# A change to a kernel

A Trainium2 kernel in raw Bass. Each change is traced through the code before it is run; then its result is given, and at the end why.

## The inputs

From the reference program:

~~~python
kernel_name = 'mk_gnn_preln_d1_gnn_r8_b86b4c'
_drawn_inputs = setup_inputs
def setup_inputs(seed: int=0):
    np.random.seed(seed)
    _w = jnp.asarray
    def _rec_inputs():
        import jax
        import jax.numpy as jnp
        _gk = jax.random.key(seed)
        x = -0.000202 + 1 * jax.random.normal(jax.random.fold_in(_gk, 1), (12500, 64), jnp.float32)
        src = jax.random.randint(jax.random.fold_in(_gk, 2), (400000,), 0, 12500, jnp.int32)
        dst = jax.random.randint(jax.random.fold_in(_gk, 3), (400000,), 0, 12500, jnp.int32)
        _o = jnp.argsort(dst, stable=True)
        src = src[_o]
        dst = dst[_o]
        return (x, src, dst)
    x, src, dst = _rec_inputs()
    def _L0_gnn_setup():
        import jax, jax.numpy as jnp
        import numpy as np
        N = 12500
        E = 150000
        D = 64
        L = 3
        key = jax.random.key(seed)
        ks = jax.random.split(key, 8)
        s = 1.0 / np.float32(np.sqrt(D))
        x = jax.random.normal(ks[0], (N, D), jnp.float32)
        edge_index = jax.random.randint(ks[1], (2, E), 0, N, dtype=jnp.int32)
        W1 = jax.random.normal(ks[2], (L, D, D), jnp.float32) * s
        b1 = jnp.zeros((L, D), jnp.float32)
        W2 = jax.random.normal(ks[3], (L, D, D), jnp.float32) * s
        b2 = jnp.zeros((L, D), jnp.float32)
        Wf = jax.random.normal(ks[4], (D, D), jnp.float32) * s
        bf = jnp.zeros((D,), jnp.float32)
        return {'x': x, 'edge_index': edge_index, 'W1': W1, 'b1': b1, 'W2': W2, 'b2': b2, 'Wf': Wf, 'bf': bf}
    _L0_gnn_all = _L0_gnn_setup()
    _L0_gnn_in = {k: v for k, v in _L0_gnn_all.items() if k in ('W1', 'b1', 'W2', 'b2', 'Wf', 'bf')}
    del _L0_gnn_all
    return {'x': x, 'src': src, 'dst': dst, 'L0_gnn_W1': _L0_gnn_in['W1'], 'L0_gnn_b1': _L0_gnn_in['b1'], 'L0_gnn_W2': _L0_gnn_in['W2'], 'L0_gnn_b2': _L0_gnn_in['b2'], 'L0_gnn_Wf': _L0_gnn_in['Wf'], 'L0_gnn_bf': _L0_gnn_in['bf']}
def setup_inputs(seed=0):
    import zlib
    import numpy as np
    out = dict(_drawn_inputs(seed))
    spreads = {'L0_gnn_b1': (0.0, 0.1), 'L0_gnn_b2': (0.0, 0.1), 'L0_gnn_bf': (0.0, 2.0)}
    factors = {'x': 119.276}
    for name, (base, spread) in spreads.items():
        noise = np.random.default_rng([zlib.crc32(name.encode()), seed]).standard_normal(out[name].shape)
        drawn = base * np.exp(spread * noise) if base else spread * noise
        out[name] = jnp.asarray(drawn.astype(out[name].dtype))
    for name, factor in factors.items():
        out[name] = (out[name] * factor).astype(out[name].dtype)
    return out
~~~

## The kernel

This version passes the check below. Parts that the changes do not touch are left out, as marked.

~~~python
from contextlib import ExitStack
import numpy as np
import concourse.bass as bass
from concourse import mybir
from concourse.alu_op_type import AluOpType as ALU
F32, F16, F8 = mybir.dt.float32, mybir.dt.float16, mybir.dt.float8e4
I32, U16, U8 = mybir.dt.int32, mybir.dt.uint16, mybir.dt.uint8
ACT = mybir.ActivationFunctionType
AX = mybir.AxisListType
ds = bass.ds
P = 128
N, D, L, E = 12500, 64, 3, 400000
KT = -(-N // P)
NP = KT * P
TAIL = N - (KT - 1) * P
GN = 4
HALF = NP // 2
HALF_T = KT // 2
HI = P // GN
LO = HALF // HI
TG = P // GN
MAIN, OVER = 128, 64
WIN = MAIN + OVER
GRAN = 16
ROWS = E // GRAN
FAN = 32
TOP = -(-ROWS // FAN)
LAST_START = ROWS - WIN // GRAN
WT = -(-KT * TG // P)
PAIRS = TG // 2
TRIO = 3
WAVE = 4
MAINS = 2 * WAVE
WKEYS = WAVE * TRIO
BATCH = 2
KINDS = 3
KEYS = KINDS * PAIRS * TRIO
NIBBLE = 16
COUNT_UNIT = 2.0 ** -9
LO_BITS = 9
PK = 100
PC = E // PK
ROUND = 12582912.0
BIG = 1 << 24
HOTS = 4
PSLOTS = 3
BUILD = KT // 2
TB = PAIRS // BATCH
IB = 2 * TB
TW = PAIRS // WAVE
IW = 2 * TW
WB = WAVE // BATCH
KEEP_LAG = 2
WITH = LO + 2
NB = 448
SBB = 4
SBC = NB * SBB
SBH = SBC // 2
SBT = SBC // P
SB = NP // SBC
CK = 7
CH = KT // CK
RING = 4
WIDE = 2
SLOT_LOADS = [len(range(s, CH, RING)) for s in range(RING)]
ORDER = [c for c in range(CH) if c % SB < SB - 1] + [SB - 1, CH - 1]
EARLY = CH - 2
EARLY_PEAKS = 2 * (SB - 1)
SCALED = 2.0 ** 10
SCALED_LIMIT = 2.0 ** 15
EPS = 1e-5
LN_SUM_TO_MEAN = 1.0 / D
def gnn_kernel(nc, x, src, dst, W1, b1, W2, b2, Wf, bf, out):
    ctx = ExitStack()
    with ctx:
        def sb(name, shape, dt):
            return ctx.enter_context(nc.sbuf_tensor(name, shape, dt))
        def sem(name):
            return ctx.enter_context(nc.semaphore(name))
        def scratch(name, shape, dt):
            return nc.dram_tensor(name, shape, dt, kind="Internal").ap()
# ... lines 82 to 90 left out
        hT = sb("hT", [P, NP], F32)
        msg = sb("msg", [P, KT, D], F32)
        parts = sb("parts", [P, KT, P], F16)
# ... lines 94 to 101 left out
        ident16 = sb("ident16", [P, P], F16)
        ones = sb("ones", [P, P], F32)
        ones16 = sb("ones16", [P, 2], F16)
        iota = sb("iota", [P, LO], F16)
        node_i = sb("node_i", [P, WT], I32)
        node = sb("node", [P, WT], F32)
        node_hi = sb("node_hi", [P, WT], F32)
        cnt = sb("cnt", [P, WT], F32)
        row = sb("row", [P, WT], F32)
        row_i = sb("row_i", [P, WT], I32)
# ... lines 112 to 119 left out
        ARENA = 95232
        arena = sb("arena", [P, ARENA], U8)
        def view(at, shape, dt, rows=P):
            size = {F32: 4, I32: 4, F16: 2, U8: 1}[dt]
            n = size * int(np.prod(shape))
            assert at % 4 == 0 and at + n <= ARENA
            v = arena[0:rows, at:at + n].bitcast(dt)
            if len(shape) == 2:
                v = v.rearrange("p (a b) -> p a b", a=shape[0])
            if len(shape) == 3:
                v = v.rearrange("p (a b c) -> p a b c", a=shape[0], b=shape[1])
            return v, at + n
        dst_t, at = view(0, [PC], I32, PK)
        src_t, at = view(at, [PC], I32, PK)
        pa, at = view(at, [PC], F32, PK)
        pb, at = view(at, [PC], F32, PK)
        pc, at = view(at, [PC], I32, PK)
        firsts, at = view(at, [ROWS // PK], I32, PK)
        first_i, at = view(at, [TOP], I32, 1)
        first_f, at = view(at, [TOP], F32, 1)
        keys, at = view(0, [4 * WT, KEYS], F16)
        win, end = view(at, [WT, WIN], I32)
        win_row, end = view(end, [WT, WIN], I32)
        win_rowf = win_row.bitcast(F32)
        fan, end = view(end, [WT, FAN], I32)
        fan_f, _ = view(at, [WT, FAN], F32)
        compare, _ = view(at, [TOP], F32)
        col_key, end = view(ARENA - 2 * KINDS * WT * 2 * P, [WT, 2 * P], F16)
        row_key, end = view(end, [WT, 2 * P], F16)
        weight, end = view(end, [WT, 2 * P], F16)
        assert end <= ARENA
        hot_c, at = view(at, [HOTS, WKEYS, WITH], F16)
        hot_r, at = view(at, [HOTS, WKEYS, P], F16)
        stage, at = view(at, [2 * TG, LO], U8)
        key_now = sb("key_now", [P, 2, KEYS, 2], F16)
# ... lines 155 to 157 left out
        row_edges, _ = view(ARENA - 2 * BUILD * IB * 2 * BATCH, [BUILD * IB, 2 * BATCH], F16)
        ring, at = view(0, [RING, CK * SBH], U8)
        spread, at = view(at, [WIDE, 2, CK * SBH], U8)
        zP, at = view(at, [SBC], F32)
        U, at = view(at, [SBC], F32, D)
        hN, at = view(at, [SBC], F32, D)
        V, at = view(at, [SBC], F32, D)
        x_t, at = view(at, [SBT, D], F32)
        out_t, at = view(at, [SBT, D], F32)
        tile_h, at = view(0, [D], F32)
        tile_agg, at = view(at, [D], F32)
        tile_x, at = view(at, [D], F32)
        tile_z, at = view(at, [D], F32)
        tile_hn, at = view(at, [D], F32)
        tile_m, at = view(at, [D], F32)
        zT_g, at = view(at, [P], F32, D)
        uT_g, at = view(at, [P], F32, D)
        hT_g, at = view(at, [P], F32, D)
        vT_g, at = view(at, [P], F32, D)
        e_dst, at = view(at, [1], I32)
        e_src, at = view(at, [1], I32)
        e_to, at = view(at, [1], I32)
        e_srcf, at = view(at, [1], F32)
        e_seen, at = view(at, [1], F32)
        e_msg, at = view(at, [D], F32)
        e_agg, at = view(at, [D], F32)
        e_diag, at = view(at, [P], F32)
        e_same, at = view(at, [P], F32)
        e_before, at = view(at, [P], F32)
        below, at = view(at, [P], F32)
        ps = ctx.enter_context(nc.psum_tensor("ps", [P, 8, 512], F32))
        s = {n: sem(n) for n in (
            "dst_loaded", "src_loaded", "x_loaded", "weights_loaded", "constants_made", "pad_made", "x_padded",
            "firsts_made", "firsts_stored", "tops_loaded", "tops_cast", "tops_spread",
            "packed_made", "packed_stored", "rows_found", "fans_gathered", "starts_found", "windows_gathered",
            "vector_chain", "variance_made", "root_made", "h0_made", "h0_stored", "h0_turned", "h0_kept", "h_zeroed",
            "keys_made", "keys_turned", "keys_kept", "keys_copied", "overs_copied", "rows_made", "hots_made", "overs_weighted", "inverses_made", "batch_multiplied", "batch_kept",
            "counts_stored_0", "counts_stored_1",
            "h_copied", "hidden0_done", "hidden0_kept", "message0_done", "message_kept",
            "peak_found", "peak_made", "peak_shared", "scale_made", "upper_made", "parts_made",
# ... lines 198 to 202 left out
            "tensor", "scalar", "vector", "loaded", "stored", "zeros_made", "agg_cleared", "below_made")}
        es = [{n: sem(f"edges_{n}_{l}") for n in (
            "dst_loaded", "src_loaded", "messages", "sums", "vector", "tensor", "added")} for l in range(L)]
        counts_loaded = [sem(f"counts_loaded_{r}") for r in range(RING)]
        counts_stored = [s["counts_stored_0"], s["counts_stored_1"]]
        chain = [0]
        def link(ins, eng):
            chain[0] += 1
            ins.then_inc(s["vector_chain"], 1)
            eng.wait_ge(s["vector_chain"], chain[0])
        passed = {e: sem(f"waits_passed_{e}") for e in ("sync", "scalar", "tensor", "gpsimd")}
        def wait_alone(eng, semaphore, value):
            eng.wait_ge(semaphore, value)
            if not isinstance(value, int):
                eng.sem_inc(passed[{"SP": "sync", "Activation": "scalar", "PE": "tensor", "Pool": "gpsimd"}[eng.engine.name]], 1)
        TILE_SIGNALS = {"tensor": [3] + [6] * (L - 1) + [4], "scalar": [2] + [4] * (L - 1) + [3],
                        "vector": [2] + [3] * (L - 1) + [3], "loaded": [16] + [32] * (L - 1) + [48],
                        "stored": [16] + [32] * (L - 1) + [16]}
        EDGE_CHUNKS = E // P
        def tiles_before(kind, l, t):
            each = TILE_SIGNALS[kind]
            return t * each[l + 1] + KT * sum(each[:l + 1])
        def general(eng, tile, edges):
            eng.wait_ge(s["verdict"], 1)
            fine = eng.value_load(good_i[0:1, 0:1], min_val=0, max_val=1)
            with eng.If(fine < 1):
                for l in range(-1, L):
                    if tile is not None:
                        with eng.Fori(0, KT - 1) as i:
                            tile(l, i)
                        tile(l, KT - 1)
                    if edges is not None and l < L - 1:
                        edges(l + 1)
        block = ctx.enter_context(nc.Block())
        @block.sync
        def _(sp):
            sp.dma_start(dst_t, dst.rearrange("(p c) -> p c", p=PK)).then_inc(s["dst_loaded"], 16)
            sp.dma_start(src_t, src.rearrange("(p c) -> p c", p=PK)).then_inc(s["src_loaded"], 16)
            weights = [(W1s[0:D], W1.rearrange("l k m -> k l m")), (W1s[D:P], W1.rearrange("l k m -> k l m")),
                       (W2s[:], W2.rearrange("l k m -> k l m")), (Wfs[:], Wf), (b1s[:], b1.rearrange("l d -> d l")),
# ... lines 243 to 259 left out
            sp.wait_ge(s["h0_made"], 1)
            sp.dma_start(h0_dram.rearrange("(k p) d -> p k d", p=P), msg[:]).then_inc(s["h0_stored"], 16)
            with sp.Fori(0, BUILD) as i:
                for u in range(2):
                    wait_alone(sp, s["batch_kept"], i * IB + (u + 1) * TB)
                    sp.dma_start(counts_dram[ds(i * 2 + u, 1)].rearrange("k g p n -> p (k g) n"),
                                 stage[:, u * TG:(u + 1) * TG, :]).then_inc(counts_stored[u], 16)
            sp.wait_ge(counts_stored[0], 16 * BUILD)
            sp.wait_ge(counts_stored[1], 16 * BUILD)
            def load_stretch(sbase, l, first):
                g = sbase + l * SB
                for c in range(CH):
                    r = c % RING
# ... lines 273 to 327 left out
            def edges(l):
                sp.wait_ge(gs["stored"], tiles_before("stored", l, 0))
                sp.wait_ge(gs["zeros_made"], 1)
                sp.dma_start(agg_dram.rearrange("(k p) d -> p k d", p=P), msg[:]).then_inc(gs["agg_cleared"], 16)
                sp.wait_ge(gs["agg_cleared"], 16 * (l + 1))
                with sp.Fori(0, EDGE_CHUNKS) as c:
                    sp.dma_start(e_dst, dst[ds(c * P, P)].unsqueeze(1)).then_inc(es[l]["dst_loaded"], 16)
                    sp.dma_start(e_src, src[ds(c * P, P)].unsqueeze(1)).then_inc(es[l]["src_loaded"], 16)
                    wait_alone(sp, es[l]["added"], c * 16 + 16)
            general(sp, tile, edges)
        @block.gpsimd
        def _(pool):
            nc.gpsimd.memset(msg[:, KT - 1, :], 0.0).then_inc(s["x_padded"], 1)
            pool.wait_ge(s["x_padded"], 1)
            pool.dma_start(msg[:, 0:KT - 1, :], x[0:(KT - 1) * P, :].rearrange("(k p) d -> p k d", p=P)).then_inc(
                s["x_loaded"], 16)
            pool.dma_start(msg[0:TAIL, KT - 1, :], x[(KT - 1) * P:N, :]).then_inc(s["x_loaded"], 16)
            nc.gpsimd.memset(pad_i[:], BIG).then_inc(s["pad_made"], 1)
            nc.gpsimd.memset(ones16[:], 1.0).then_inc(s["constants_made"], 1)
            nc.gpsimd.memset(ones[:], 1.0).then_inc(s["constants_made"], 1)
            nc.gpsimd.iota(iota[:], pattern=[[1, LO]], base=0, channel_multiplier=0,
                           allow_small_or_imprecise_dtypes=True).then_inc(s["constants_made"], 1)
            nc.gpsimd.iota(node_i[:], pattern=[[GN * P, WT]], base=0, channel_multiplier=GN).then_inc(
                s["constants_made"], 1)
            pool.wait_ge(s["constants_made"], 4)
            nc.gpsimd.affine_select(out=ident[:], in_=ones[:], compare_op=ALU.is_equal, fill=0.0, base=0,
                                    pattern=[[-1, P]], channel_multiplier=1).then_inc(s["constants_made"], 1)
            pool.wait_ge(s["constants_made"], 5)
            nc.gpsimd.tensor_copy(ident16[:], ident[:]).then_inc(s["constants_made"], 1)
            pool.wait_ge(s["constants_made"], 6)
            nc.gpsimd.memset(hT[D:P, :], 0.0).then_inc(s["h_zeroed"], 1)
            pool.wait_ge(s["h_zeroed"], 1)
            pool.wait_ge(s["rows_found"], 1)
            pool.wait_ge(s["firsts_stored"], 32)
            for t in range(WT):
                pool.indirect_dma_start(fan[:, t, :], None, firsts_dram.rearrange("(r f) -> r f", f=FAN),
                                        bass.IndirectOffsetOnAxis(ap=row_i[:, t:t + 1], axis=0)).then_inc(
                    s["fans_gathered"], 16)
            pool.wait_ge(s["starts_found"], 1)
            pool.wait_ge(s["packed_stored"], 16)
            for t in range(WT):
                pool.indirect_dma_start(win[:, t, :], None, packed_dram.rearrange("(r f) -> r f", f=GRAN),
                                        bass.IndirectOffsetOnAxis(ap=start_i[:, t:t + 1], axis=0)).then_inc(
                    s["windows_gathered"], 16)
            pool.wait_ge(s["h0_kept"], -(-KT // 4))
            pool.wait_ge(s["keys_kept"], WT)
            def copy_keys(i, u, first):
                if not first:
                    pool.wait_ge(s["hots_made"], ((i - 1) * 2 + u + 1) * TW)
                tile_keys = keys[:, ds(i * 2 + u, 1), :].rearrange("p a k -> p (a k)")
                nc.gpsimd.tensor_copy(key_now[:, u, :, :], tile_keys.unsqueeze(2).to_broadcast([P, KEYS, 2])).then_inc(
                    s["keys_copied"], 1)
                if not first:
                    pool.wait_ge(s["overs_weighted"], ((i - 1) * 2 + u + 1) * TB)
                weights = tile_keys[:, 2 * PAIRS * TRIO:].rearrange("p (b c) -> p b c", c=WKEYS)[:, :, MAINS:WKEYS]
                nc.gpsimd.tensor_copy(over_weight[:, u, :, :], weights).then_inc(s["overs_copied"], 1)
            def prepare(i, first):
                if not first:
                    pool.wait_ge(s["hidden0_done"], i)
                nc.gpsimd.tensor_copy(hS[:], hT[0:D, ds(i * 2 * P, 2 * P)]).then_inc(s["h_copied"], 1)
                for q in range(IW):
                    u, slot = q // TW, q % HOTS
                    if q % TW == 0:
                        wait_alone(pool, s["keys_copied"], i * 2 + u + 1)
                    if not first or q >= HOTS:
                        wait_alone(pool, s["batch_multiplied"], i * IB + (q - HOTS + 1) * WB)
# ... lines 394 to 422 left out
            def edges(l):
                if l == 0:
                    nc.gpsimd.affine_select(out=below, in_=ones[:], compare_op=ALU.is_gt, fill=0.0, base=0,
                                            pattern=[[-1, P]], channel_multiplier=1).then_inc(gs["below_made"], 1)
                with pool.Fori(0, EDGE_CHUNKS) as c:
                    wait_alone(pool, es[l]["dst_loaded"], c * 16 + 16)
                    pool.indirect_dma_start(e_msg, None, m_dram, bass.IndirectOffsetOnAxis(ap=e_dst, axis=0)).then_inc(
                        es[l]["messages"], 16)
                    wait_alone(pool, es[l]["src_loaded"], c * 16 + 16)
                    pool.indirect_dma_start(e_agg, None, agg_dram, bass.IndirectOffsetOnAxis(ap=e_src, axis=0)).then_inc(
                        es[l]["sums"], 16)
                    wait_alone(pool, es[l]["vector"], c * 7 + 7)
                    pool.indirect_dma_start(agg_dram, bass.IndirectOffsetOnAxis(ap=e_to, axis=0), e_agg, None,
                                            bounds_check=NP - 1, oob_is_err=False).then_inc(es[l]["added"], 16)
            general(pool, None, edges)
        @block.vector
        def _(dve):
            v = nc.vector
            dve.wait_ge(s["dst_loaded"], 16)
            v.tensor_copy(firsts, dst_t.rearrange("p (c g) -> p c g", g=GRAN)[:, :, 0]).then_inc(s["firsts_made"], 1)
            dve.wait_ge(s["src_loaded"], 16)
            link(v.tensor_scalar(pa, src_t, 1.0 / LO, -0.5 + 1.0 / 1024, ALU.mult, ALU.add), dve)
            link(v.tensor_scalar(pb, pa, ROUND, ROUND, ALU.add, ALU.subtract), dve)
            link(v.scalar_tensor_tensor(pc, pb, -float(LO), src_t, ALU.mult, ALU.add), dve)
            link(v.tensor_scalar(pa, src_t, float(HALF), HI - 0.5, ALU.is_ge, ALU.mult), dve)
            link(v.tensor_tensor(pb, pb, pa, ALU.subtract), dve)
            link(v.scalar_tensor_tensor(pa, dst_t, float(HI), pb, ALU.mult, ALU.add), dve)
            link(v.tensor_scalar(dst_t, pa, float(1 << LO_BITS), None, ALU.mult), dve)
            v.tensor_tensor(pc, dst_t, pc, ALU.bitwise_or).then_inc(s["packed_made"], 1)
            dve.wait_ge(s["constants_made"], 4)
            link(v.tensor_copy(node[:], node_i[:]), dve)
            link(v.tensor_scalar(node_hi[:], node[:], float(HI), None, ALU.mult), dve)
            dve.wait_ge(s["tops_loaded"], 16)
            v.tensor_copy(first_f, first_i).then_inc(s["tops_cast"], 1)
            dve.wait_ge(s["tops_spread"], 1)
            dve.wait_ge(s["packed_stored"], 16)
            half = TOP // 2
            tops = ps[:, 0:2, 0:half]
            comp = compare.rearrange("p (a b) -> p a b", a=2)
            for t in range(WT):
                link(v.tensor_scalar(comp, tops, node[:, t:t + 1], None, ALU.is_lt), dve)
                link(v.tensor_reduce(cnt[:, t:t + 1], comp, AX.XY, ALU.add), dve)
            link(v.tensor_scalar(row[:], cnt[:], -1.0, 0.0, ALU.add, ALU.max), dve)
            v.tensor_copy(row_i[:], row[:]).then_inc(s["rows_found"], 1)
            dve.wait_ge(s["x_loaded"], 32)
            sq = parts[:].rearrange("p k c -> p (k c)").bitcast(F32).rearrange("p (k d) -> p k d", d=D)
            mean, var, inv, tmp = (stat[:, j, :] for j in range(4))
            def wide(a):
                return a.unsqueeze(2).to_broadcast([P, KT, D])
            link(v.tensor_reduce(mean, msg[:], AX.X, ALU.add), dve)
            link(v.tensor_scalar(mean, mean, LN_SUM_TO_MEAN, None, ALU.mult), dve)
            link(v.tensor_tensor(msg[:], msg[:], wide(mean), ALU.subtract), dve)
            link(v.tensor_tensor(sq, msg[:], msg[:], ALU.mult), dve)
            link(v.tensor_reduce(var, sq, AX.X, ALU.add), dve)
            v.tensor_scalar(var, var, LN_SUM_TO_MEAN, EPS, ALU.mult, ALU.add).then_inc(s["variance_made"], 1)
            dve.wait_ge(s["root_made"], 1)
            link(v.reciprocal(inv, inv), dve)
            link(v.tensor_tensor(tmp, inv, inv, ALU.mult), dve)
            link(v.tensor_tensor(tmp, tmp, var, ALU.mult), dve)
            link(v.tensor_scalar(tmp, tmp, -0.5, 1.5, ALU.mult, ALU.add), dve)
            link(v.tensor_tensor(inv, inv, tmp, ALU.mult), dve)
            v.scalar_tensor_tensor(msg[:], msg[:], 0.0, wide(inv), ALU.max, ALU.mult).then_inc(s["h0_made"], 1)
            dve.wait_ge(s["fans_gathered"], 16 * WT)
            nodes = node[:].unsqueeze(2).to_broadcast([P, WT, FAN])
            link(v.tensor_tensor(fan_f, fan, nodes, ALU.is_lt), dve)
            link(v.tensor_reduce(cnt[:], fan_f, AX.X, ALU.add), dve)
            link(v.tensor_scalar(cnt[:], cnt[:], -1.0, 0.0, ALU.add, ALU.max), dve)
            link(v.scalar_tensor_tensor(row[:], row[:], float(FAN), cnt[:], ALU.mult, ALU.add), dve)
            v.tensor_scalar(start_i[:], row[:], float(LAST_START), None, ALU.min).then_inc(s["starts_found"], 1)
            dve.wait_ge(s["windows_gathered"], 16 * WT)
            link(v.tensor_scalar(win_row, win, LO_BITS, None, ALU.arith_shift_right), dve)
            link(v.tensor_scalar(win, win, (1 << LO_BITS) - 1, None, ALU.bitwise_and), dve)
            link(v.tensor_tensor(win_rowf, win_row, node_hi[:].unsqueeze(2).to_broadcast([P, WT, WIN]),
                                 ALU.subtract), dve)
            link(v.tensor_scalar(row_key[:, :, 0:WIN], win_rowf, float(P), -1.0, ALU.min, ALU.max), dve)
            link(v.tensor_scalar(win_rowf, win, float(1 << (LO_BITS - 1)), NIBBLE - 1.0, ALU.is_ge, ALU.mult), dve)
            link(v.tensor_scalar(weight[:, :, 0:WIN], win_rowf, 1.0, None, ALU.add), dve)
            link(v.tensor_scalar(win, win, (1 << (LO_BITS - 1)) - 1, None, ALU.bitwise_and), dve)
            link(v.tensor_copy(col_key[:, :, 0:WIN], win), dve)
            for key in (row_key, weight):
                link(v.tensor_copy(key[:, :, WIN:2 * P], key[:, :, MAIN:WIN]), dve)
            v.tensor_copy(col_key[:, :, WIN:2 * P], col_key[:, :, MAIN:WIN]).then_inc(s["keys_made"], 1)
            for t in range(WT):
                dve.wait_ge(s["keys_turned"], t + 1)
                bank = ps[:, 4 + t % 4, :].bitcast(F16).rearrange("p (a g) -> p a g", a=8)
                to = keys[:, 4 * t:4 * t + 4, :]
                for j in range(KINDS):
                    kind = to[:, :, j * PAIRS * TRIO:(j + 1) * PAIRS * TRIO].rearrange("p k (b c) -> p k b c", c=WKEYS)
                    v.tensor_copy(kind[:, :, :, 0:MAINS],
                                  bank[:, 2 * j, :].rearrange("p (k b c) -> p k b c", k=4, c=MAINS))
                    over = bank[:, 2 * j + 1, :].rearrange("p (k b pair two) -> p k b pair two", k=4, pair=WAVE, two=2)
                    v.tensor_copy(kind[0:OVER, :, :, MAINS:WKEYS], over[0:OVER, :, :, :, 0])
                    last = v.tensor_copy(kind[OVER:P, :, :, MAINS:WKEYS], over[OVER:P, :, :, :, 1])
                last.then_inc(s["keys_kept"], 1)
            dve.wait_ge(s["keys_kept"], WT)
            def hot_tile(i, first):
                def compare_keys(out, width, key):
                    v_shape = [P, WKEYS, width // 2, 2]
                    return v.tensor_tensor(
                        out.rearrange("p c (m two) -> p c m two", two=2),
                        iota[:, 0:width].rearrange("p (m two) -> p m two", two=2).unsqueeze(1).to_broadcast(v_shape),
                        key.unsqueeze(2).to_broadcast(v_shape), ALU.is_equal)
# ... lines 525 to 686 left out
            def edges(l):
                with dve.Fori(0, EDGE_CHUNKS) as c:
# ... lines 689 to 699 left out
                    dve.wait_ge(es[l]["vector"], c * 7 + 5)
                    v.scalar_tensor_tensor(e_to, e_seen, 65536.0, e_srcf, ALU.mult, ALU.add).then_inc(
                        es[l]["vector"], 1)
                    dve.wait_ge(es[l]["tensor"], c * 2 + 2)
                    dve.wait_ge(es[l]["sums"], c * 16 + 16)
                    v.tensor_tensor(e_agg, e_agg, ps[:, 7, 0:D], ALU.add).then_inc(es[l]["vector"], 1)
            general(dve, tile, edges)
        @block.scalar
        def _(act):
            a = nc.scalar
            act.wait_ge(s["variance_made"], 1)
            a.activation(stat[:, 2, :], stat[:, 1, :], ACT.Sqrt).then_inc(s["root_made"], 1)
            for n in range(-(-KT // 4)):
                w = min(4, KT - 4 * n) * P
                act.wait_ge(s["h0_turned"], n + 1)
                last = a.copy(hT[0:D, n * 4 * P:n * 4 * P + w], ps[0:D, 2 + n % 2, 0:w])
                last.then_inc(s["h0_kept"], 1)
            act.wait_ge(s["weights_loaded"], 16 * 8)
            def weight_overs(i, q):
                slot = q // WB % HOTS
                if q % TB == 0:
                    wait_alone(act, s["overs_copied"], i * 2 + q // TB + 1)
                if q % WB == 0:
                    wait_alone(act, s["rows_made"], i * IW + q // WB + 1)
                for n in range(q % WB * BATCH, (q % WB + 1) * BATCH):
                    rows = hot_r[:, slot, MAINS + n, :]
                    last = a.activation(rows, rows, ACT.Copy, scale=over_weight[:, q // TB, q // WB % TW, n:n + 1])
                last.then_inc(s["overs_weighted"], 1)
# ... lines 728 to 801 left out
            def tile(l, i):
                pe_before = tiles_before("tensor", l, i)
                relu, plain = ACT.Relu, ACT.Identity
                act.wait_ge(gs["tensor"], pe_before + 1)
                a.copy(zT_g, ps[0:D, 0, 0:P]).then_inc(gs["scalar"], 1)
                if l >= 0:
                    act.wait_ge(gs["tensor"], pe_before + 2)
                    a.activation(uT_g, ps[0:D, 1, 0:P], relu, bias=b1s[:, l:l + 1]).then_inc(gs["scalar"], 1)
                    act.wait_ge(gs["tensor"], pe_before + 3)
                    a.activation(hT_g, ps[0:D, 2, 0:P], plain, bias=b2s[:, l:l + 1]).then_inc(gs["scalar"], 1)
                if l < L - 1:
                    act.wait_ge(gs["tensor"], pe_before + (2 if l == -1 else 5))
                    a.activation(vT_g, ps[0:D, 4, 0:P], relu, bias=b1s[:, l + 1:l + 2]).then_inc(gs["scalar"], 1)
            general(act, tile, None)
        @block.tensor
        def _(pe):
            t = nc.tensor
            pe.wait_ge(s["constants_made"], 6)
            pe.wait_ge(s["tops_cast"], 1)
            half = TOP // 2
            for j in range(2):
                last = t.matmul(ps[:, j, 0:half], ones[0:1, :], first_f[:, j * half:(j + 1) * half], start=True, stop=True)
            last.then_inc(s["tops_spread"], 1)
            pe.wait_ge(s["h0_made"], 1)
            for n in range(-(-KT // 4)):
                if n >= 2:
                    pe.wait_ge(s["h0_kept"], n - 1)
                for j in range(min(4, KT - 4 * n)):
                    last = t.transpose(ps[0:D, 2 + n % 2, j * P:(j + 1) * P], msg[:, 4 * n + j, :], ident[:])
                last.then_inc(s["h0_turned"], 1)
            pe.wait_ge(s["keys_made"], 1)
            for n in range(WT):
                if n >= 4:
                    pe.wait_ge(s["keys_kept"], n - 3)
                bank = ps[:, 4 + n % 4, :].bitcast(F16).rearrange("p (a g) -> p a g", a=8)
                for j, key in enumerate((row_key, col_key, weight)):
                    for k in range(2):
                        last = t.transpose(bank[:, 2 * j + k, :], key[:, n, k * P:(k + 1) * P], ident16[:])
                last.then_inc(s["keys_turned"], 1)
            pe.wait_ge(s["weights_loaded"], 16 * 8)
            pe.wait_ge(s["h0_kept"], -(-KT // 4))
            pe.wait_ge(s["keys_kept"], WT)
            def multiply_tile(i, first):
                for q in range(IB):
                    hot, slot = q // WB % HOTS, q % PSLOTS
                    if q % WB == 0:
                        wait_alone(pe, s["hots_made"], i * IW + q // WB + 1)
                        wait_alone(pe, s["inverses_made"], i * IW + q // WB + 1)
                    wait_alone(pe, s["overs_weighted"], i * IB + q + 1)
                    if q >= PSLOTS:
                        wait_alone(pe, s["batch_kept"], i * IB + q - PSLOTS + 1)
                    elif not first:
                        before = max(k for k in range(IB) if k % PSLOTS == slot)
# ... lines 855 to 964 left out
            def edges(l):
                with pe.Fori(0, EDGE_CHUNKS) as c:
                    wait_alone(pe, es[l]["vector"], c * 7 + 2)
                    t.matmul(ps[:, 6, 0:P], ones[:], e_diag, start=True, stop=True).then_inc(es[l]["tensor"], 1)
                    wait_alone(pe, es[l]["vector"], c * 7 + 3)
                    wait_alone(pe, es[l]["messages"], c * 16 + 16)
                    t.matmul(ps[:, 7, 0:D], e_same, e_msg, start=True, stop=True).then_inc(es[l]["tensor"], 1)
            general(pe, tile, edges)
_INS = ["x", "src", "dst", "L0_gnn_W1", "L0_gnn_b1", "L0_gnn_W2", "L0_gnn_b2", "L0_gnn_Wf", "L0_gnn_bf"]
def kernel(**inputs):
# ... lines 975 to 980 left out
    for name in _INS:
        a = _np.ascontiguousarray(inputs[name])
        arrays[f"in_{name}_dram"] = a
        args.append(nc.dram_tensor(f"in_{name}_dram", a.shape, _mybir.dt.from_np(a.dtype), kind="ExternalInput").ap())
    args.append(nc.dram_tensor("out_dram", (N, D), _mybir.dt.float32, kind="ExternalOutput").ap())
# ... lines 986 to 989 left out
~~~

## The check

Each version is built for the chip and then run in the instruction-level simulator with its race detector on. The run must end, and the outputs must be finite and agree with the reference within bounds. A version can fail by a data race, a semaphore race, a deadlock, NaN or inf, wrong values, a read of memory that it has not written, or a refusal by the build. The simulator fills memory that was never written with NaN and refuses most reads of bytes that still belong to an earlier tile.

## Change 1, to the kernel above

~~~diff
--- before.py
+++ after.py
@@ -23,10 +23,11 @@
 WIN = MAIN + OVER
 GRAN = 16
 ROWS = E // GRAN
-FAN = 32
+FAN = 128
 TOP = -(-ROWS // FAN)
 LAST_START = ROWS - WIN // GRAN
 WT = -(-KT * TG // P)
+KG = 5
 PAIRS = TG // 2
 TRIO = 3
 WAVE = 4
@@ -137,13 +138,13 @@
         firsts, at = view(at, [ROWS // PK], I32, PK)
         first_i, at = view(at, [TOP], I32, 1)
         first_f, at = view(at, [TOP], F32, 1)
-        keys, at = view(0, [4 * WT, KEYS], F16)
+        keys, at = view(0, [KINDS, 4 * WT, KEYS // KINDS], F16)
         win, end = view(at, [WT, WIN], I32)
         win_row, end = view(end, [WT, WIN], I32)
         win_rowf = win_row.bitcast(F32)
-        fan, end = view(end, [WT, FAN], I32)
-        fan_f, _ = view(at, [WT, FAN], F32)
-        compare, _ = view(at, [TOP], F32)
+        fan = hT[:, 0:WT * FAN].bitcast(I32).rearrange("p (t f) -> p t f", f=FAN)
+        compare = hT[:, 0:WT * TOP].rearrange("p (t f) -> p t f", f=TOP)
+        compare_fan = hT[:, WT * FAN:2 * WT * FAN].rearrange("p (t f) -> p t f", f=FAN)
         col_key, end = view(ARENA - 2 * KINDS * WT * 2 * P, [WT, 2 * P], F16)
         row_key, end = view(end, [WT, 2 * P], F16)
         weight, end = view(end, [WT, 2 * P], F16)
@@ -191,7 +192,8 @@
             "firsts_made", "firsts_stored", "tops_loaded", "tops_cast", "tops_spread",
             "packed_made", "packed_stored", "rows_found", "fans_gathered", "starts_found", "windows_gathered",
             "vector_chain", "variance_made", "root_made", "h0_made", "h0_stored", "h0_turned", "h0_kept", "h_zeroed",
-            "keys_made", "keys_turned", "keys_kept", "keys_copied", "overs_copied", "rows_made", "hots_made", "overs_weighted", "inverses_made", "batch_multiplied", "batch_kept",
+            "quotients_made", "x_centred", "squares_made", "columns_found", "columns_kept",
+            "keys_made", "keys_turned", "mains_kept", "overs_kept", "keys_copied", "overs_copied", "rows_made", "hots_made", "overs_weighted", "inverses_made", "batch_multiplied", "batch_kept",
             "counts_stored_0", "counts_stored_1",
             "h_copied", "hidden0_done", "hidden0_kept", "message0_done", "message_kept",
             "peak_found", "peak_made", "peak_shared", "scale_made", "upper_made", "parts_made",
@@ -233,6 +235,10 @@
                         tile(l, KT - 1)
                     if edges is not None and l < L - 1:
                         edges(l + 1)
+        def key_bank(n):
+            return ps[:, 4 + n % 4, 0:KINDS * P].bitcast(F16).rearrange("p (j two g) -> p j two g", two=2, g=P)
+        def key_rows(n):
+            return keys[:, :, 4 * n:4 * n + 4, :].rearrange("p j k (b c) -> p j (k b) c", c=WKEYS)
         block = ctx.enter_context(nc.Block())
         @block.sync
         def _(sp):
@@ -337,11 +343,6 @@
             general(sp, tile, edges)
         @block.gpsimd
         def _(pool):
-            nc.gpsimd.memset(msg[:, KT - 1, :], 0.0).then_inc(s["x_padded"], 1)
-            pool.wait_ge(s["x_padded"], 1)
-            pool.dma_start(msg[:, 0:KT - 1, :], x[0:(KT - 1) * P, :].rearrange("(k p) d -> p k d", p=P)).then_inc(
-                s["x_loaded"], 16)
-            pool.dma_start(msg[0:TAIL, KT - 1, :], x[(KT - 1) * P:N, :]).then_inc(s["x_loaded"], 16)
             nc.gpsimd.memset(pad_i[:], BIG).then_inc(s["pad_made"], 1)
             nc.gpsimd.memset(ones16[:], 1.0).then_inc(s["constants_made"], 1)
             nc.gpsimd.memset(ones[:], 1.0).then_inc(s["constants_made"], 1)
@@ -355,8 +356,12 @@
             pool.wait_ge(s["constants_made"], 5)
             nc.gpsimd.tensor_copy(ident16[:], ident[:]).then_inc(s["constants_made"], 1)
             pool.wait_ge(s["constants_made"], 6)
-            nc.gpsimd.memset(hT[D:P, :], 0.0).then_inc(s["h_zeroed"], 1)
-            pool.wait_ge(s["h_zeroed"], 1)
+            pool.wait_ge(s["tops_loaded"], 16)
+            nc.gpsimd.memset(msg[:, KT - 1, :], 0.0).then_inc(s["x_padded"], 1)
+            pool.wait_ge(s["x_padded"], 1)
+            pool.dma_start(msg[:, 0:KT - 1, :], x[0:(KT - 1) * P, :].rearrange("(k p) d -> p k d", p=P)).then_inc(
+                s["x_loaded"], 16)
+            pool.dma_start(msg[0:TAIL, KT - 1, :], x[(KT - 1) * P:N, :]).then_inc(s["x_loaded"], 16)
             pool.wait_ge(s["rows_found"], 1)
             pool.wait_ge(s["firsts_stored"], 32)
             for t in range(WT):
@@ -369,17 +374,22 @@
                 pool.indirect_dma_start(win[:, t, :], None, packed_dram.rearrange("(r f) -> r f", f=GRAN),
                                         bass.IndirectOffsetOnAxis(ap=start_i[:, t:t + 1], axis=0)).then_inc(
                     s["windows_gathered"], 16)
+            nc.gpsimd.memset(hT[D:P, :], 0.0).then_inc(s["h_zeroed"], 1)
+            pool.wait_ge(s["h_zeroed"], 1)
             pool.wait_ge(s["h0_kept"], -(-KT // 4))
-            pool.wait_ge(s["keys_kept"], WT)
+            pool.wait_ge(s["mains_kept"], WT)
+            pool.wait_ge(s["overs_kept"], WT)
             def copy_keys(i, u, first):
                 if not first:
                     pool.wait_ge(s["hots_made"], ((i - 1) * 2 + u + 1) * TW)
-                tile_keys = keys[:, ds(i * 2 + u, 1), :].rearrange("p a k -> p (a k)")
-                nc.gpsimd.tensor_copy(key_now[:, u, :, :], tile_keys.unsqueeze(2).to_broadcast([P, KEYS, 2])).then_inc(
+                tile_keys = keys[:, :, ds(i * 2 + u, 1), :].rearrange("p j a k -> p j (a k)")
+                nc.gpsimd.tensor_copy(
+                    key_now[:, u, :, :].rearrange("p (j k) two -> p j k two", j=KINDS),
+                    tile_keys.unsqueeze(3).to_broadcast([P, KINDS, KEYS // KINDS, 2])).then_inc(
                     s["keys_copied"], 1)
                 if not first:
                     pool.wait_ge(s["overs_weighted"], ((i - 1) * 2 + u + 1) * TB)
-                weights = tile_keys[:, 2 * PAIRS * TRIO:].rearrange("p (b c) -> p b c", c=WKEYS)[:, :, MAINS:WKEYS]
+                weights = tile_keys[:, 2, :].rearrange("p (b c) -> p b c", c=WKEYS)[:, :, MAINS:WKEYS]
                 nc.gpsimd.tensor_copy(over_weight[:, u, :, :], weights).then_inc(s["overs_copied"], 1)
             def prepare(i, first):
                 if not first:
@@ -440,8 +450,19 @@
             v = nc.vector
             dve.wait_ge(s["dst_loaded"], 16)
             v.tensor_copy(firsts, dst_t.rearrange("p (c g) -> p c g", g=GRAN)[:, :, 0]).then_inc(s["firsts_made"], 1)
-            dve.wait_ge(s["src_loaded"], 16)
-            link(v.tensor_scalar(pa, src_t, 1.0 / LO, -0.5 + 1.0 / 1024, ALU.mult, ALU.add), dve)
+            dve.wait_ge(s["constants_made"], 4)
+            link(v.tensor_copy(node[:], node_i[:]), dve)
+            link(v.tensor_scalar(node_hi[:], node[:], float(HI), None, ALU.mult), dve)
+            dve.wait_ge(s["tops_loaded"], 16)
+            v.tensor_copy(first_f, first_i).then_inc(s["tops_cast"], 1)
+            dve.wait_ge(s["tops_spread"], 1)
+            shape = [P, WT, TOP]
+            link(v.tensor_tensor(compare, ps[:, 0, 0:TOP].unsqueeze(1).to_broadcast(shape),
+                                 node[:].unsqueeze(2).to_broadcast(shape), ALU.is_lt), dve)
+            link(v.tensor_reduce(cnt[:], compare, AX.X, ALU.add), dve)
+            link(v.tensor_scalar(row[:], cnt[:], -1.0, 0.0, ALU.add, ALU.max), dve)
+            v.tensor_copy(row_i[:], row[:]).then_inc(s["rows_found"], 1)
+            dve.wait_ge(s["quotients_made"], 1)
             link(v.tensor_scalar(pb, pa, ROUND, ROUND, ALU.add, ALU.subtract), dve)
             link(v.scalar_tensor_tensor(pc, pb, -float(LO), src_t, ALU.mult, ALU.add), dve)
             link(v.tensor_scalar(pa, src_t, float(HALF), HI - 0.5, ALU.is_ge, ALU.mult), dve)
@@ -449,21 +470,13 @@
             link(v.scalar_tensor_tensor(pa, dst_t, float(HI), pb, ALU.mult, ALU.add), dve)
             link(v.tensor_scalar(dst_t, pa, float(1 << LO_BITS), None, ALU.mult), dve)
             v.tensor_tensor(pc, dst_t, pc, ALU.bitwise_or).then_inc(s["packed_made"], 1)
-            dve.wait_ge(s["constants_made"], 4)
-            link(v.tensor_copy(node[:], node_i[:]), dve)
-            link(v.tensor_scalar(node_hi[:], node[:], float(HI), None, ALU.mult), dve)
-            dve.wait_ge(s["tops_loaded"], 16)
-            v.tensor_copy(first_f, first_i).then_inc(s["tops_cast"], 1)
-            dve.wait_ge(s["tops_spread"], 1)
-            dve.wait_ge(s["packed_stored"], 16)
-            half = TOP // 2
-            tops = ps[:, 0:2, 0:half]
-            comp = compare.rearrange("p (a b) -> p a b", a=2)
-            for t in range(WT):
-                link(v.tensor_scalar(comp, tops, node[:, t:t + 1], None, ALU.is_lt), dve)
-                link(v.tensor_reduce(cnt[:, t:t + 1], comp, AX.XY, ALU.add), dve)
-            link(v.tensor_scalar(row[:], cnt[:], -1.0, 0.0, ALU.add, ALU.max), dve)
-            v.tensor_copy(row_i[:], row[:]).then_inc(s["rows_found"], 1)
+            dve.wait_ge(s["fans_gathered"], 16 * WT)
+            nodes = node[:].unsqueeze(2).to_broadcast([P, WT, FAN])
+            link(v.tensor_tensor(compare_fan, fan, nodes, ALU.is_lt), dve)
+            link(v.tensor_reduce(cnt[:], compare_fan, AX.X, ALU.add), dve)
+            link(v.tensor_scalar(cnt[:], cnt[:], -1.0, 0.0, ALU.add, ALU.max), dve)
+            link(v.scalar_tensor_tensor(row[:], row[:], float(FAN), cnt[:], ALU.mult, ALU.add), dve)
+            v.tensor_scalar(start_i[:], row[:], float(LAST_START), None, ALU.min).then_inc(s["starts_found"], 1)
             dve.wait_ge(s["x_loaded"], 32)
             sq = parts[:].rearrange("p k c -> p (k c)").bitcast(F32).rearrange("p (k d) -> p k d", d=D)
             mean, var, inv, tmp = (stat[:, j, :] for j in range(4))
@@ -471,8 +484,8 @@
                 return a.unsqueeze(2).to_broadcast([P, KT, D])
             link(v.tensor_reduce(mean, msg[:], AX.X, ALU.add), dve)
             link(v.tensor_scalar(mean, mean, LN_SUM_TO_MEAN, None, ALU.mult), dve)
-            link(v.tensor_tensor(msg[:], msg[:], wide(mean), ALU.subtract), dve)
-            link(v.tensor_tensor(sq, msg[:], msg[:], ALU.mult), dve)
+            v.tensor_tensor(msg[:], msg[:], wide(mean), ALU.subtract).then_inc(s["x_centred"], 1)
+            dve.wait_ge(s["squares_made"], 1)
             link(v.tensor_reduce(var, sq, AX.X, ALU.add), dve)
             v.tensor_scalar(var, var, LN_SUM_TO_MEAN, EPS, ALU.mult, ALU.add).then_inc(s["variance_made"], 1)
             dve.wait_ge(s["root_made"], 1)
@@ -482,39 +495,34 @@
             link(v.tensor_scalar(tmp, tmp, -0.5, 1.5, ALU.mult, ALU.add), dve)
             link(v.tensor_tensor(inv, inv, tmp, ALU.mult), dve)
             v.scalar_tensor_tensor(msg[:], msg[:], 0.0, wide(inv), ALU.max, ALU.mult).then_inc(s["h0_made"], 1)
-            dve.wait_ge(s["fans_gathered"], 16 * WT)
-            nodes = node[:].unsqueeze(2).to_broadcast([P, WT, FAN])
-            link(v.tensor_tensor(fan_f, fan, nodes, ALU.is_lt), dve)
-            link(v.tensor_reduce(cnt[:], fan_f, AX.X, ALU.add), dve)
-            link(v.tensor_scalar(cnt[:], cnt[:], -1.0, 0.0, ALU.add, ALU.max), dve)
-            link(v.scalar_tensor_tensor(row[:], row[:], float(FAN), cnt[:], ALU.mult, ALU.add), dve)
-            v.tensor_scalar(start_i[:], row[:], float(LAST_START), None, ALU.min).then_inc(s["starts_found"], 1)
-            dve.wait_ge(s["windows_gathered"], 16 * WT)
-            link(v.tensor_scalar(win_row, win, LO_BITS, None, ALU.arith_shift_right), dve)
-            link(v.tensor_scalar(win, win, (1 << LO_BITS) - 1, None, ALU.bitwise_and), dve)
-            link(v.tensor_tensor(win_rowf, win_row, node_hi[:].unsqueeze(2).to_broadcast([P, WT, WIN]),
-                                 ALU.subtract), dve)
-            link(v.tensor_scalar(row_key[:, :, 0:WIN], win_rowf, float(P), -1.0, ALU.min, ALU.max), dve)
-            link(v.tensor_scalar(win_rowf, win, float(1 << (LO_BITS - 1)), NIBBLE - 1.0, ALU.is_ge, ALU.mult), dve)
-            link(v.tensor_scalar(weight[:, :, 0:WIN], win_rowf, 1.0, None, ALU.add), dve)
-            link(v.tensor_scalar(win, win, (1 << (LO_BITS - 1)) - 1, None, ALU.bitwise_and), dve)
-            link(v.tensor_copy(col_key[:, :, 0:WIN], win), dve)
-            for key in (row_key, weight):
-                link(v.tensor_copy(key[:, :, WIN:2 * P], key[:, :, MAIN:WIN]), dve)
-            v.tensor_copy(col_key[:, :, WIN:2 * P], col_key[:, :, MAIN:WIN]).then_inc(s["keys_made"], 1)
-            for t in range(WT):
-                dve.wait_ge(s["keys_turned"], t + 1)
-                bank = ps[:, 4 + t % 4, :].bitcast(F16).rearrange("p (a g) -> p a g", a=8)
-                to = keys[:, 4 * t:4 * t + 4, :]
-                for j in range(KINDS):
-                    kind = to[:, :, j * PAIRS * TRIO:(j + 1) * PAIRS * TRIO].rearrange("p k (b c) -> p k b c", c=WKEYS)
-                    v.tensor_copy(kind[:, :, :, 0:MAINS],
-                                  bank[:, 2 * j, :].rearrange("p (k b c) -> p k b c", k=4, c=MAINS))
-                    over = bank[:, 2 * j + 1, :].rearrange("p (k b pair two) -> p k b pair two", k=4, pair=WAVE, two=2)
-                    v.tensor_copy(kind[0:OVER, :, :, MAINS:WKEYS], over[0:OVER, :, :, :, 0])
-                    last = v.tensor_copy(kind[OVER:P, :, :, MAINS:WKEYS], over[OVER:P, :, :, :, 1])
-                last.then_inc(s["keys_kept"], 1)
-            dve.wait_ge(s["keys_kept"], WT)
+            def make_keys(n):
+                t = slice(n * KG, (n + 1) * KG)
+                dve.wait_ge(s["windows_gathered"], 16 * (n + 1) * KG)
+                link(v.tensor_scalar(win_row[:, t, :], win[:, t, :], LO_BITS, None, ALU.arith_shift_right), dve)
+                link(v.tensor_scalar(win[:, t, :], win[:, t, :], (1 << LO_BITS) - 1, None, ALU.bitwise_and), dve)
+                v.tensor_scalar(weight[:, t, 0:WIN], win[:, t, :], float(1 << (LO_BITS - 1)), NIBBLE - 1.0, ALU.is_ge,
+                                ALU.mult)
+                link(v.tensor_tensor(win_rowf[:, t, :], win_row[:, t, :],
+                                     node_hi[:, t].unsqueeze(2).to_broadcast([P, KG, WIN]), ALU.subtract), dve)
+                v.tensor_scalar(win[:, t, :], win[:, t, :], (1 << (LO_BITS - 1)) - 1, None, ALU.bitwise_and).then_inc(
+                    s["columns_found"], 1)
+                link(v.tensor_scalar(weight[:, t, 0:WIN], weight[:, t, 0:WIN], 1.0, None, ALU.add), dve)
+                link(v.tensor_scalar(row_key[:, t, 0:WIN], win_rowf[:, t, :], float(P), -1.0, ALU.min, ALU.max), dve)
+                v.tensor_copy(row_key[:, t, WIN:2 * P], row_key[:, t, MAIN:WIN])
+                v.tensor_copy(weight[:, t, WIN:2 * P], weight[:, t, MAIN:WIN]).then_inc(s["keys_made"], 1)
+            def keep_overs(n):
+                dve.wait_ge(s["keys_turned"], n + 1)
+                over = key_bank(n)[:, :, 1, :].rearrange("p j (b pair two) -> p j b pair two", pair=WAVE, two=2)
+                to = key_rows(n)[:, :, :, MAINS:WKEYS]
+                v.tensor_copy(to[0:OVER], over[0:OVER, :, :, :, 0])
+                v.tensor_copy(to[OVER:P], over[OVER:P, :, :, :, 1]).then_inc(s["overs_kept"], 1)
+            for n in range(WT // KG):
+                make_keys(n)
+                for m in range((n - 1) * KG if n else 0, n * KG):
+                    keep_overs(m)
+            for m in range(WT - KG, WT):
+                keep_overs(m)
+            dve.wait_ge(s["overs_kept"], WT)
             def hot_tile(i, first):
                 def compare_keys(out, width, key):
                     v_shape = [P, WKEYS, width // 2, 2]
@@ -707,13 +715,32 @@
         @block.scalar
         def _(act):
             a = nc.scalar
+            act.wait_ge(s["src_loaded"], 16)
+            a.activation(pa, src_t, ACT.Copy, scale=1.0 / LO, bias=-0.5 + 1.0 / 1024).then_inc(s["quotients_made"], 1)
+            act.wait_ge(s["x_centred"], 1)
+            a.activation(parts[:].rearrange("p k c -> p (k c)").bitcast(F32).rearrange("p (k d) -> p k d", d=D), msg[:],
+                         ACT.Square).then_inc(s["squares_made"], 1)
             act.wait_ge(s["variance_made"], 1)
             a.activation(stat[:, 2, :], stat[:, 1, :], ACT.Sqrt).then_inc(s["root_made"], 1)
-            for n in range(-(-KT // 4)):
+            def keep_mains(n):
+                act.wait_ge(s["keys_turned"], n + 1)
+                a.copy(key_rows(n)[:, :, :, 0:MAINS],
+                       key_bank(n)[:, :, 0, :].rearrange("p j (b c) -> p j b c", c=MAINS)).then_inc(s["mains_kept"], 1)
+            turns = -(-KT // 4)
+            for n in range(turns):
                 w = min(4, KT - 4 * n) * P
                 act.wait_ge(s["h0_turned"], n + 1)
-                last = a.copy(hT[0:D, n * 4 * P:n * 4 * P + w], ps[0:D, 2 + n % 2, 0:w])
-                last.then_inc(s["h0_kept"], 1)
+                a.copy(hT[0:D, n * 4 * P:n * 4 * P + w], ps[0:D, 2 + n % 2, 0:w]).then_inc(s["h0_kept"], 1)
+                if n % KG == 1:
+                    m = n // KG
+                    t = slice(m * KG, (m + 1) * KG)
+                    act.wait_ge(s["columns_found"], m + 1)
+                    a.copy(col_key[:, t, 0:WIN], win[:, t, :])
+                    a.copy(col_key[:, t, WIN:2 * P], win[:, t, MAIN:WIN]).then_inc(s["columns_kept"], 1)
+                if n >= KG:
+                    keep_mains(n - KG)
+            for n in range(turns - KG, WT):
+                keep_mains(n)
             act.wait_ge(s["weights_loaded"], 16 * 8)
             def weight_overs(i, q):
                 slot = q // WB % HOTS
@@ -818,29 +845,33 @@
             t = nc.tensor
             pe.wait_ge(s["constants_made"], 6)
             pe.wait_ge(s["tops_cast"], 1)
-            half = TOP // 2
-            for j in range(2):
-                last = t.matmul(ps[:, j, 0:half], ones[0:1, :], first_f[:, j * half:(j + 1) * half], start=True, stop=True)
-            last.then_inc(s["tops_spread"], 1)
+            t.matmul(ps[:, 0, 0:TOP], ones[0:1, :], first_f, start=True, stop=True).then_inc(s["tops_spread"], 1)
             pe.wait_ge(s["h0_made"], 1)
-            for n in range(-(-KT // 4)):
+            turns = -(-KT // 4)
+            def turn_keys(n):
+                pe.wait_ge(s["keys_made"], n // KG + 1)
+                pe.wait_ge(s["columns_kept"], n // KG + 1)
+                if n >= 4:
+                    pe.wait_ge(s["mains_kept"], n - 3)
+                    pe.wait_ge(s["overs_kept"], n - 3)
+                for j, key in enumerate((row_key, col_key, weight)):
+                    for k in range(2):
+                        last = t.transpose(key_bank(n)[:, j, k, :], key[:, n, k * P:(k + 1) * P], ident16[:])
+                last.then_inc(s["keys_turned"], 1)
+            for n in range(turns):
                 if n >= 2:
                     pe.wait_ge(s["h0_kept"], n - 1)
                 for j in range(min(4, KT - 4 * n)):
                     last = t.transpose(ps[0:D, 2 + n % 2, j * P:(j + 1) * P], msg[:, 4 * n + j, :], ident[:])
                 last.then_inc(s["h0_turned"], 1)
-            pe.wait_ge(s["keys_made"], 1)
-            for n in range(WT):
-                if n >= 4:
-                    pe.wait_ge(s["keys_kept"], n - 3)
-                bank = ps[:, 4 + n % 4, :].bitcast(F16).rearrange("p (a g) -> p a g", a=8)
-                for j, key in enumerate((row_key, col_key, weight)):
-                    for k in range(2):
-                        last = t.transpose(bank[:, 2 * j + k, :], key[:, n, k * P:(k + 1) * P], ident16[:])
-                last.then_inc(s["keys_turned"], 1)
+                if n >= KG:
+                    turn_keys(n - KG)
+            for n in range(turns - KG, WT):
+                turn_keys(n)
             pe.wait_ge(s["weights_loaded"], 16 * 8)
             pe.wait_ge(s["h0_kept"], -(-KT // 4))
-            pe.wait_ge(s["keys_kept"], WT)
+            pe.wait_ge(s["mains_kept"], WT)
+            pe.wait_ge(s["overs_kept"], WT)
             def multiply_tile(i, first):
                 for q in range(IB):
                     hot, slot = q // WB % HOTS, q % PSLOTS
~~~

### Trace

1. Hunks in order.
   - Constants: FAN 32→128, new KG=5.
   - Arena: `keys` becomes [3, 100, 48]; `fan`, `compare` and `compare_fan` move into `hT`.
   - Semaphores: `keys_kept` splits into `mains_kept` and `overs_kept`; `quotients_made`, `x_centred`, `squares_made`, `columns_found` and `columns_kept` are new.
   - `key_bank` and `key_rows`: PSUM banks 4 to 7 and the `keys` views.
   - Pool: x loads move after `tops_loaded`, the `hT[D:P]` memset moves after the window gathers, and `copy_keys` takes the new layout.
   - Vector: the tops search moves first and the fan search before the layer norm. Key making runs in five groups, with `keep_overs` between them.
   - Scalar: quotients, squares, `col_key` copies and `keep_mains`.
   - Tensor: one tops matmul; `turn_keys` is interleaved with the h0 transposes.

2. Constants. KT=98, WT=25, ROWS=25000, TOP=ceil(25000/128)=196, and 196·128=25088 leaves 88 pad entries. The matmul `ps[:, 0, 0:TOP]` is 784 bytes wide, inside one bank. `fan` uses hT columns 0..3199, `compare` 25·196=4900 columns, and `compare_fan` 3200..6399, all below 12544. The pad store and `firsts_dram` are in left-out lines, so their sizes stay open here.

3. Is hT reused too early? The fan gathers wait for `rows_found`, which follows the reduce of `compare` through `link`. `compare_fan` is read before `starts_found`. The pool memset of `hT[D:P]` waits for `starts_found`. The scalar engine writes `hT[0:D]` only after `h0_turned`, hence after `h0_made`, which follows the fan search in vector order behind linked waits. This closes.

4. Front end. Scalar reads `src_t` into `pa` and signals `quotients_made`; vector waits for it before using `pa`. `x_centred` guards the squares, and `squares_made` guards the reduce into `var`. The old wait on `packed_stored` before the compare disappears because `fan` no longer lies in the arena. The window gathers still wait for `packed_stored`. `src_t` and `pa` were last read before `packed_made`. No fault here.

5. Does the schedule progress? At scalar n=1, m=0, `columns_found` ≥1 comes from `make_keys(0)`, which needs 80 on `windows_gathered`. The gathers depend on `starts_found` and `packed_stored`. PE n=5 calls `turn_keys(0)`, needing `keys_made` 1 and `columns_kept` 1, both reachable. At PE n=9, `turn_keys(4)` needs `mains_kept` ≥1 and `overs_kept` ≥1. Scalar n=5 gives the first main, after h0_turned 6, which PE posted at n=5. Vector reaches `keep_overs(0)` after `make_keys(1)`. At scalar n=6, `columns_found` ≥2 is then already obtainable. At n=11, `columns_found` ≥3 needs `keep_overs(4)`, hence `turn_keys(4)` at PE n=9, and PE n=9 needs `h0_kept` ≥8 besides the waits of `turn_keys(4)`. The last trips: scalar n=21 needs `columns_found` ≥5, thus `keys_turned` ≥15, from PE n=19, which needs `h0_kept` ≥18 and `mains_kept` ≥11; scalar n=15 gives the eleventh main. There is no cycle.

6. Who reads a key bank, and when? After `turn_keys(0)` raises `keys_turned` to 1, scalar runs `act.wait_ge(s["keys_turned"], n + 1)` and copies `key_bank(n)[:, :, 0, :]`. Vector runs `dve.wait_ge(s["keys_turned"], n + 1)` and copies `key_bank(n)[:, :, 1, :]`. For n=0 both read bank 4; mains take all 128 partitions, overs take 0..63 and then 64..127. No semaphore runs between `keep_mains(0)` and `keep_overs(0)`. The Trainium skill's page "PSUM — Partial Sum Buffer" states that ScalarE and VectorE reading one bank and quadrant together raise `PSUM_COLLISION`, disjoint columns included. Before the change only vector read these banks. This is a bank conflict possible from the first turn.

7. The PE's reuse of a bank: `turn_keys(4)` writes bank 4 again after `mains_kept` ≥1 and `overs_kept` ≥1. Both readers are done, so writer against reader closes.

8. Arena bytes. `keys` is 0..28800; `win` is 25·192·4=19200 bytes, 28800..48000; `win_row` is 48000..67200. `col_key` starts at 95232−38400=56832 and ends at 69632; `row_key` ends at 82432 and `weight` at 95232. So `col_key` lies over the upper part of `win_row`. Formerly `col_key` was written after the last use of `win_row`. Is that still so by groups?
   - `win_row` groups of 3840 bytes: g2 55680..59520, g3 59520..63360, g4 63360..67200.
   - `col_key` groups of 2560 bytes: c0 56832..59392, c1 59392..61952, c2 61952..64512, c3 64512..67072, c4 67072..69632.

9. c0 against g2. `make_keys(2)` follows `keep_overs(4)`, which waits for `keys_turned` ≥5, and that means PE has read tiles 0..4. This pair is ordered.

10. c1 against g2. Scalar writes c1 at its n=6. PE n=9 waits for `h0_kept` ≥8, which lies later in scalar's queue, so c1 is issued before `turn_keys(4)`. Vector then starts `make_keys(2)` and writes `win_row[:, 14, 160:192]` at 59392..59520, which is `col_key[:, 5, 0:64]`. PE reads that slice in `turn_keys(5)` at n=10 after waiting for `keys_made` ≥2, `columns_kept` ≥2, `mains_kept` ≥2 and `overs_kept` ≥2. None of those waits concerns `make_keys(2)`, and vector waits only for `keys_turned` 5. The write and the read are unordered.

11. c2 against g3 is larger. Scalar writes c2 at n=11. `make_keys(3)` starts at `keys_turned` ≥10, reached at PE n=14, which needs `h0_kept` ≥13. It writes 59520..63360, over c2's 61952..63360, covering tiles 10, 11 and part of 12. `turn_keys(10)` at PE n=15 reads tile 10, with no wait separating the two. If vector wins, shifted row numbers stand in place of columns, so counts would also be wrong.

12. The window waits: `dve.wait_ge(s["windows_gathered"], 16 * (n + 1) * KG)` takes 80 of 400 while 25 gathers share one semaphore. The skill's "DMA: Bandwidth & Descriptors" warns that increments of a later DMA can fill such a count before an earlier one lands. On that reading tile 4's window could be read while still arriving, an unordered access as well. Whether the simulator treats one gather queue as in order is not shown.

13. Operands. `key_rows` merges k (stride 48) with b (stride 12), giving [P, 3, 16, 8] for mains and [P, 3, 16, 4] for overs; `key_bank` uses 1536 bytes of a 2048-byte bank, and transposes write even runs of 128 fp16. The pool copy of four dims stays in SBUF. No refusal shows.

14. Weighing: the `win_row` and `col_key` overlap is unordered on every schedule, and the two-engine reads of one key bank are unordered from turn 0. Both are forecast as a data race. Damaged values rank after it. The shared window count is a lesser rival, as a semaphore race.

Verdict before the run: it fails with a data race (chance of passing: 5 in 100).

### Result

The version failed with a semaphore race.

~~~text
SemaphoreRace: DVE (I-1322) waits for semaphore $117 windows_gathered >= 80, which can be met by Pool (I-858) (incremented it to 16), Pool (I-861) (incremented it to 32), Pool (I-864) (incremented it to 48), Pool (I-867) (incremented it to 64), Pool (I-870) (incremented it to 80) and also by Pool (I-918) (incremented it to 336), Pool (I-921) (incremented it to 352), Pool (I-924) (incremented it to 368), Pool (I-927) (incremented it to 384), Pool (I-930) (incremented it to 400): on hardware the wait may pass after either.
~~~

## Trying a fix

Step 12 found this: DVE's wait for 80 on `windows_gathered` can be met by Pool's gathers reaching 80 or by those reaching 336 to 400. Pool must hold each group until the previous one lands. Steps 6, 10 and 11 are mended too.

~~~diff
--- before.py
+++ after.py
@@ -141,5 +141,6 @@
         keys, at = view(0, [KINDS, 4 * WT, KEYS // KINDS], F16)
         win, end = view(at, [WT, WIN], I32)
-        win_row, end = view(end, [WT, WIN], I32)
+        win_row = parts[:].rearrange("p k c -> p (k c)")[:, 0:2 * WT * WIN].bitcast(I32).rearrange(
+            "p (t f) -> p t f", f=WIN)
         win_rowf = win_row.bitcast(F32)
         fan = hT[:, 0:WT * FAN].bitcast(I32).rearrange("p (t f) -> p t f", f=FAN)
@@ -372,4 +373,6 @@
             pool.wait_ge(s["packed_stored"], 16)
             for t in range(WT):
+                if t and t % KG == 0:
+                    pool.wait_ge(s["windows_gathered"], 16 * t)
                 pool.indirect_dma_start(win[:, t, :], None, packed_dram.rearrange("(r f) -> r f", f=GRAN),
                                         bass.IndirectOffsetOnAxis(ap=start_i[:, t:t + 1], axis=0)).then_inc(
@@ -512,5 +515,5 @@
                 v.tensor_copy(weight[:, t, WIN:2 * P], weight[:, t, MAIN:WIN]).then_inc(s["keys_made"], 1)
             def keep_overs(n):
-                dve.wait_ge(s["keys_turned"], n + 1)
+                dve.wait_ge(s["mains_kept"], n + 1)
                 over = key_bank(n)[:, :, 1, :].rearrange("p j (b pair two) -> p j b pair two", pair=WAVE, two=2)
                 to = key_rows(n)[:, :, :, MAINS:WKEYS]
~~~

Gathers 5 to 24 now start only after the counts before them land, so no later increment can fill an earlier wait. `win_row` needs 19200 of the 25088 bytes of `parts`, free after the linked reduce of `sq`, and no longer meets `col_key`. Waiting for `mains_kept` orders the two bank readers; `make_keys(2)` then needs the fifth main, kept at scalar n=9, before n=11, so no cycle appears. A left-out early use of `parts` is the main risk. Chance of passing: 82 in 100.

The patched version failed with a data race.

~~~text
RaceCondition: Single-core race (core 0)
WRITE(arena) without proper synchronization with prior op READ(arena) which is Pool instruction #706, but this WRITE is only synchronized with Pool instructions through #705. The current op is SDMA packets on HWDGE queue of SP (qSPDynamicHW) engines 0,1,2,3,4,5,6,7,8,9,10,11,12,13,14,15 (#114 on engine 0).
Prior Instruction I-1067 :  PL TensorCopy out=[dt.float16@key_now_set+288:[[576, 128], [1, 288]]] in=[dt.float16@arena_set:R[Pool_tmp_1074][[47616, 128], [4800, 3], [1, 48], [0, 2]]]  update:S[keys_copied]++1
Current Instruction I-102 :  SP DMACopy out=[dt.uint8@arena_set+6272:[[95232, 128], [896, 7], [1, 896]]] in=[dt.uint8@counts_dram_set+5619712:[[6272, 128], [802816, 7], [1, 896]]] queue=qSPDynamicHW mode=Copy oob_is_err=True cce_op=AluOpType.bypass single_packet=False ant_dge_precooked=True  update:S[counts_loaded_1]+=16
~~~

### A second try, on top of the first

The semaphore race is gone; a fault that it hid now shows. I-1067, Pool's copy from `keys` into `key_now`, is unordered with I-102, SP's load of `ring` slot 1, bytes 6272 to 12543. The copy of tile 97 feeds `hots_made` and so the stored counts. The late reader is therefore likely a left-out prefetch of tiles 98 and 99, which nobody consumes. Old rows 98 and 99 lay at 28224 to 28799, past the ring's 25088 bytes. The new `keys` layout puts kind 0 of row 99 at 9504 to 9599 and kind 1 at 19104 to 19199, in slots 1 and 3. SP waits only for `counts_stored`. It must also wait for all 2 * BUILD + 2 = 100 increments of `keys_copied`, which keeps the layout.

~~~diff
--- before.py
+++ after.py
@@ -274,4 +274,5 @@
             sp.wait_ge(counts_stored[0], 16 * BUILD)
             sp.wait_ge(counts_stored[1], 16 * BUILD)
+            sp.wait_ge(s["keys_copied"], 2 * BUILD + 2)
             def load_stretch(sbase, l, first):
                 g = sbase + l * SB
~~~

The wait puts every ring load behind the last Pool read of `keys` for `key_now`. The last copy needs only `hots_made` at 98 * TW, which DVE reaches without any ring load, so no cycle arises. The count of 100 rests on a left-out loop: with only 98 copies SP would hang, though then no reader would be left unordered. The last read of over weights stays at old bytes past the ring. Later left-out uses may still hide a fault. Chance of passing: 77 in 100.

The patched version passed the check.

The passing run confirms that `keys_copied` reaches 100; that the late copy is a prefetch stays a guess at left-out lines, and the version was not run on a chip. The patch cures the fault, but stops Pool between gather groups and holds overs behind mains. "SP waits only for `counts_stored`" is false: its loop also takes `batch_kept`. "needs only `hots_made`" omits `overs_weighted`, awaited earlier in Pool's queue. "Pool must hold each group" is stricter than the rule: a semaphore for each group, awaited at its full count, would also order the gathers. If the late copy is an unused prefetch, the second patch's wait changes no result and only satisfies the check. The mends for steps 6, 10 and 11 were not tested alone.

## Why change 1 failed

A partial count on a shared semaphore proves its transfers only if no later increment can stand in for them. The Trainium skill's "DMA: Bandwidth & Descriptors" says that nothing orders DMAs across the 16 engines, and records stale reads on trn2 when two DMAs in flight share a semaphore, so on a chip vector could read stale windows. The earlier wait for the full total needed every gather.

The second rule: bytes may be reused only after their last reader. The check holds a kernel to this even for a reader whose result nobody uses, though no output then depends on it.

The trace in hindsight. Step 12 found the reported fault but left it open with "Whether the simulator treats one gather queue as in order is not shown". Step 14 then ranked it a "lesser rival". The page that step 12 cited already denies completion order. Printed order also places this wait first: vector meets it at the start of `make_keys(0)`, before `keep_overs(0)` and before `make_keys(2)`, so both faults ranked above it come later.

Steps 10 and 11 stand in the code, though not run separately. The patched version moves `win_row` into `parts`, away from `col_key`. Step 6 stands too; the patched version makes vector wait for `mains_kept` before it reads a key bank.

Step 8 set `keys` out as 0..28800 but compared only `win_row` with `col_key`. The ring, which takes the same bytes later, was never set against the new row order, and the second run stopped there.

To carry over. When one full-total wait on a semaphore shared by several DMAs in flight is split into partial waits, check that no later increment can stand in for one that an awaited count is to prove. Rank such a wait by where its queue meets it, ahead of overlaps that only later instructions reach. When a buffer's layout changes, recheck every later user of its bytes against its last reads, those of padding rows included.
